# A change to a kernel

A Trainium2 kernel in raw Bass. Each change is traced through the code before it is run; then its result is given, and at the end why.

## The inputs

From the reference program:

~~~python
kernel_name = 'mk_flamingo_gated_d4_seqx_r8_96be85'
~~~

The reference program's inputs, by name, type and shape:

~~~text
x: float32 [4, 256, 256]
ctx_1024: float32 [4, 256, 128]
g_xattn: float32 [4]
g_ffn: float32 [4]
L0_xattn_Wq: float32 [128, 128]
L0_xattn_bq: float32 [128]
L0_xattn_Wk: float32 [128, 128]
L0_xattn_bk: float32 [128]
L0_ffn_gate_w: float32 [64, 256]
L0_ffn_w_gate: float32 [64, 256, 128]
L0_ffn_w_up: float32 [64, 256, 128]
L0_ffn_w_down: float32 [64, 128, 256]
L1_xattn_in_proj_w: float32 [256, 128]
L1_xattn_conv_w: float32 [256, 4]
L1_xattn_conv_b: float32 [256]
L1_xattn_x_proj_w: float32 [40, 256]
L1_xattn_dt_proj_w: float32 [256, 8]
L1_xattn_dt_proj_b: float32 [256]
L1_xattn_A_log: float32 [256, 16]
L1_xattn_D: float32 [256]
L1_ffn_A: float32 [64, 16, 256]
L1_ffn_B: float32 [64, 256, 16]
L1_ffn_W: float32 [256, 256]
L1_ffn_bias: float32 [256]
L2_xattn_Wq: float32 [256, 2048]
L2_xattn_Wk: float32 [128, 2048]
L2_xattn_Wv: float32 [128, 2048]
L2_xattn_Wo: float32 [2048, 256]
L2_xattn_gq: float32 [128]
L2_xattn_gk: float32 [128]
L2_ffn_Wr: float32 [8, 256]
L2_ffn_Wg: float32 [8, 176, 256]
L2_ffn_Wu: float32 [8, 176, 256]
L2_ffn_Wd: float32 [8, 256, 176]
L2_ffn_Wsg: float32 [352, 256]
L2_ffn_Wsu: float32 [352, 256]
L2_ffn_Wsd: float32 [256, 352]
L3_xattn_in_proj_w: float32 [256, 128]
L3_xattn_conv_w: float32 [256, 1, 4]
L3_xattn_conv_b: float32 [256]
L3_xattn_x_proj_w: float32 [40, 256]
L3_xattn_dt_proj_w: float32 [256, 8]
L3_xattn_dt_proj_b: float32 [256]
L3_xattn_A_log: float32 [256, 16]
L3_xattn_D: float32 [256]
L3_ffn_gate_w: float32 [32, 256]
L3_ffn_Wg: float32 [32, 256, 96]
L3_ffn_Wu: float32 [32, 256, 96]
L3_ffn_Wd: float32 [32, 96, 256]
L3_ffn_cWg: float32 [16, 256, 128]
L3_ffn_cWu: float32 [16, 256, 128]
L3_ffn_cWd: float32 [16, 128, 256]
~~~

## The kernel

This version passes the check below. Parts that the changes do not touch are left out, as marked.

~~~python
from contextlib import ExitStack
import concourse.bass as bass
from concourse import mybir
F32 = mybir.dt.float32
BF16 = mybir.dt.bfloat16
I32 = mybir.dt.int32
U32 = mybir.dt.uint32
ALU = mybir.AluOpType
ACT = mybir.ActivationFunctionType
AX_X = mybir.AxisListType.X
ds = bass.ds
P = 128
# ... lines 13 to 41 left out
def flamingo_kernel(nc, A, out):
    with ExitStack() as ctx:
# ... lines 44 to 62 left out
        def area(at, *shape):
# ... lines 64 to 70 left out
            elif len(shape) == 3:
# ... lines 72 to 222 left out
        DI, DS, DR, DC = 256, 16, 8, 4
        HC = DI // P
        NB = 4
        GB = DS // NB
        GROUPS = B * GB * HC
# ... lines 228 to 328 left out
        def ssm_in_act(act, m):
            if m:
                act.wait_ge(s_ssm_sum, GROUPS)
# ... lines 332 to 341 left out
        def ssm_in_dve(dve, m):
            if m:
                dve.wait_ge(s_ssm_sum, GROUPS)
# ... lines 345 to 417 left out
        def ssm_dt_part(dve, m, c, part):
# ... lines 419 to 427 left out
            elif part == 2:
                dve_link(V.tensor_tensor(s, e, t, ALU.mult))
                dve_link(V.tensor_tensor(w, s, s, ALU.mult))
            elif part == 3:
                dve_link(V.tensor_scalar(t, w, c4, None, ALU.mult))
                horner(c3)
            elif part == 4:
                horner(c2)
                horner(c1)
            elif part == 5:
# ... lines 438 to 441 left out
        def ssm_load_sp(sp, m, b, g):
            n = m * B * GB + b * GB + g
            sp.wait_ge(s_ssm_in, HC * (n - 1))
            sp.wait_ge(s_ssm_hC, HC * (n - 1))
            if g == 0 and isinstance(b, int) and b == 0:
                sp.wait_ge(s_sp_bc, 16 * (m + 1))
                sp.wait_ge(s_sp_done, m + 1)
            for k in range(2):
                ssm_row_sp(sp, m, b, g, k)
# ... lines 451 to 454 left out
        def ssm_act(act, m, b, j):
            g, c = j // HC, j % HC
            q = m * GROUPS + b * GB * HC + j
            if j == 0 and isinstance(b, int) and b == 0:
                act.wait_ge(s_A, 1)
                act.wait_ge(s_sp_done, m + 1)
            if not (isinstance(b, int) and m == 0 and b == 0 and j < 2):
                act.wait_ge(s_ssm_h, q - 1)
                act.sem_inc(s_ssm_go, 1)
            for n in range(NB):
                last = nc.scalar.activation(ssm_decay[:, j % 2, n * S + 1:(n + 1) * S], ssm_delta[:, c, ds(b * S + 1, S - 1)],
                                            ACT.Exp, scale=ssm_A[:, m, c, NB * g + n:NB * g + n + 1])
            last.then_inc(s_ssm_decay, 1)
        def ssm_in_product(dve, m, b, j):
            g, c = j // HC, j % HC
            q = m * GROUPS + b * GB * HC + j
            turns = (m * B + b) * (GB // 2) + g // 2
            dve.wait_ge(s_ssm_B[g % 2], turns * 16 + 16)
            if not (isinstance(b, int) and m == 0 and b == 0 and j < 1):
                dve.wait_ge(s_ssm_h, q)
            nc.vector.tensor_tensor(ssm_in.rearrange("p (n l) -> p n l", n=NB),
                                    ssm_B[:, g % 2, :].rearrange("p (n l) -> p n l", n=NB),
                                    ssm_du[:, c, ds(b * S, S)].unsqueeze(1).to_broadcast([P, NB, S]),
                                    ALU.mult).then_inc(s_ssm_in, 1)
        def ssm_scan(dve, m, b, j):
            q = m * GROUPS + b * GB * HC + j
            dve.wait_ge(s_ssm_in, q + 1)
            dve.wait_ge(s_ssm_decay, q + 1)
            if not (isinstance(b, int) and m == 0 and b == 0 and j < 2):
                dve.wait_ge(s_ssm_hC, q - 1)
            nc.vector.tensor_tensor_scan(ssm_h[:, j % 2, :], ssm_decay[:, j % 2, :], ssm_in, 0.0,
                                         ALU.mult, ALU.add).then_inc(s_ssm_h, 1)
        def ssm_dve(dve, m, b, j, pool=False):
            ssm_in_product(dve, m, b, j)
            ssm_scan(dve, m, b, j)
# ... lines 490 to 493 left out
        def ssm_hC(eng, ops, m, b, j):
            g = j // HC
            q = m * GROUPS + b * GB * HC + j
            turns = (m * B + b) * (GB // 2) + g // 2
            eng.wait_ge(s_ssm_h, q + 1)
            eng.wait_ge(s_ssm_C[g % 2], turns * 16 + 16)
            if not (isinstance(b, int) and b == 0 and j < 2):
                eng.wait_ge((s_ssm_sum, s_ssm_red)[m], b * GB * HC + (j - 1))
            ops.tensor_tensor(ssm_hC_buf[:, j % 2, :], ssm_h[:, j % 2, :], ssm_C[:, g % 2, :], ALU.mult).then_inc(s_ssm_hC, 1)
        def ssm_pe(pe, m, b, j):
            g, c = j // HC, j % HC
            q = m * GROUPS + b * GB * HC + j
# ... lines 506 to 508 left out
            for n in range(NB):
                last = nc.tensor.matmul(bank[6 + c][:, 0:S], ident[:, :], ssm_hC_buf[:, j % 2, n * S:(n + 1) * S],
                                        start=(g == 0 and n == 0), stop=(g == GB - 1 and n == NB - 1))
            last.then_inc(s_ssm_sum, 1)
        def ssm_out_pool(pool, m, b, j):
            c = j % HC
            q = b * GB * HC + j
            ssm_hC(pool, nc.gpsimd, m, b, j)
            pool.wait_ge(s_ssm_hC, m * GROUPS + q + 1)
            add = nc.gpsimd.tensor_tensor
            both = ssm_hC_buf[:, j % 2, 0:2 * S]
            add(both, both, ssm_hC_buf[:, j % 2, 2 * S:4 * S], ALU.add).then_inc(s_ssm_half[0], 1)
            after(pool, s_ssm_half, q + 1)
            parts = ssm_hC_buf[:, j % 2, 0:S], ssm_hC_buf[:, j % 2, S:2 * S]
            acc = ssm_acc[:, c, :]
            if j < HC:
                after(pool, s_ssm_red_y, b * HC)
                add(acc, parts[0], parts[1], ALU.add).then_inc(s_ssm_red, 1)
            else:
                pool.wait_ge(s_ssm_red, q - 1)
                add(acc, acc, parts[0], ALU.add).then_inc(s_ssm_some[0], 1)
                after(pool, s_ssm_some, b * (GB - 1) * HC + (j - HC + 1))
                add(acc, acc, parts[1], ALU.add).then_inc(s_ssm_red, 1)
        def ssm_out_dve(dve, m, b):
            for c in range(HC):
                dve.wait_ge(s_ssm_red, b * GB * HC + (GB - 1) * HC + c + 1)
                row = ssm_y[:, m, ds(b, 1), c, :].rearrange("p a l -> p (a l)")
                nc.vector.tensor_tensor(row, row, ssm_acc[:, c, :], ALU.add).then_inc(s_ssm_red_y, 1)
        def ssm_sum_dve(dve, m, b):
            dve.wait_ge(s_ssm_sum, m * GROUPS + (b + 1) * GB * HC)
# ... lines 539 to 815 left out
        todo = [w for c in range(HC) for w in f0_work[c]] + [("group", q // TURN, q % TURN) for q in range(GROUPS)]
# ... lines 817 to 846 left out
        def f0_sp(sp):
# ... lines 848 to 874 left out
            for n in range(PAIRS):
# ... lines 876 to 889 left out
                for b, j in f0_groups[n]:
                    g = b * GB + j // HC + 2
                    if j % HC == HC - 1 and g < B * GB:
                        ssm_load_sp(sp, 0, g // GB, g % GB)
# ... lines 894 to 1000 left out
        def f0_act_eng(act):
# ... lines 1002 to 1042 left out
            for n in range(PAIRS):
# ... lines 1044 to 1050 left out
                for b, j in f0_groups[n]:
                    ssm_act(act, 0, b, j)
# ... lines 1053 to 1310 left out
            nc.gpsimd.memset(ones_col[:, :], 1.0).then_inc(s_ones, 1)
            pool.wait_ge(s_l1_ld, 16 * 6)
            pool.wait_ge(s_gate, 1)
            pool_link(nc.gpsimd.tensor_tensor(l1_bias[:, :], l1_bias[:, :], tanh_g[:, 1, 1:2].to_broadcast([P, D]), ALU.mult))
            pool.wait_ge(s_y, 4 * NT)
            nc.gpsimd.tensor_tensor(x[:, :, :], x[:, :, :], l1_bias[:, :].unsqueeze(1).to_broadcast([P, NT, D]),
                                    ALU.add).then_inc(s_ones, 1)
            for i in range(NT):
                pool.wait_ge(s_l1_v, i + 1)
                if i >= 2:
                    pool.wait_ge(s_l1_Pt, i - 1)
                if i < 2:
                    pool.wait_ge(s_l1_prep, len(l1_groups))
                nc.gpsimd.tensor_tensor(l1_P[:, i % 2, :].rearrange("p (a r) -> p a r", r=R1),
                                        l1_mask[:, i % 2, :].unsqueeze(2).to_broadcast([P, A1, R1]),
                                        l1_v[:, i % 2, :].unsqueeze(1).to_broadcast([P, A1, R1]),
                                        ALU.mult).then_inc(s_l1_P, 1)
        H, HB = 16, 4
        L2_SCALE_EPS = EPS * P
        at = l1_free + 2 * AR + K1 * A1
        x_wq = area(at, 2, HD * P); at += 2 * HD * P
        x_wk = area(at, 2, P); at += 2 * P
        x_wv = area(at, 2, P); at += 2 * P
        x_wo = area(at, 2, D); at += 2 * D
        x_wvT = area(at, P); at += P
        x_M = area(at, 2, D); at += 2 * D
        x_ctx = area(at, NT, C); at += NT * C
        x_kT = area(at, 2, T); at += 2 * T
        x_qT = area(at, 2, T); at += 2 * T
        x_qsq = area(at, T); at += T
        x_P = area(at, 2, TPB * S); at += 2 * TPB * S
        x_PT = area(at, 2, TPB * S); at += 2 * TPB * S
        x_OT = area(at, 2, S); at += 2 * S
        assert at <= SSM_AT, (at, SSM_AT)
        x_k = area(0, 2 * NT, P)
        x_ksq = area(2 * NT * P, NT, P)
        ssm_acc = area(3 * NT * P, HC, S)
        assert 3 * NT * P + HC * S <= l1_free + 2 * AR + K1 * A1
        x_gqk = sb("x_gqk", [P, 2])
        x_kss = sb("x_kss", [P, NT])
        x_kve = sb("x_kve", [P, NT])
        x_rk = sb("x_rk", [P, NT])
        x_qve = sb("x_qve", [P, NT])
        x_rq = sb("x_rq", [P, 2, NT])
        x_top = sb("x_top", [P, 2, TPB])
        x_nb = sb("x_nb", [P, 2, TPB])
        x_sum = sb("x_sum", [P, B, TPB])
        x_inv = sb("x_inv", [P, B, TPB])
        s_x_g = sem("s_x_g")
        s_x_gqk = sem("s_x_gqk")
        s_x_w = [sem(f"s_x_w{r}") for r in range(2)]
        s_x_wo_ld = sem("s_x_wo_ld")
        s_x_wk = [(s_f0_w[4 + r], 48 * PAIRS // WRING) for r in range(2)]
        s_x_vo = [(s_f0_w[6 + r], 48 * PAIRS // WRING) for r in range(2)]
        (s_x_K, s_x_Kc, s_x_ksq, s_x_kve, s_x_rk, s_x_khat, s_x_kt, s_x_kTc, s_x_q, s_x_qc, s_x_qsq, s_x_ss,
         s_x_qve, s_x_rq, s_x_S, s_x_top, s_x_max, s_x_exp, s_x_inv, s_x_M, s_x_Pt, s_x_PTc, s_x_O, s_x_Oc, s_x_wo,
         s_x_add) = (sem("s_x_" + n) for n in (
             "K Kc ksq kve rk khat kt kTc q qc qsq ss qve rq S top max exp inv M Pt PTc O Oc wo add").split())
        s_x_vT, s_x_vTc, s_x_Mc = (s_l0_energy, B), (s_l0_attT, B), (s_l0_attTp, B)
        s_ssm_half, s_ssm_some = (s_l0_out, B), (s_l0_att, B)
        def after(eng, sem_, value):
            if not (isinstance(value, int) and value <= 0):
                if isinstance(sem_, tuple):
# ... lines 1374 to 1381 stand in the diff
            sp.dma_start(x_gqk[:, 0:1], A["L2_xattn_gq"].rearrange("(p a) -> p a", a=1)).then_inc(s_x_g, 16)
            sp.dma_start(x_gqk[:, 1:2], A["L2_xattn_gk"].rearrange("(p a) -> p a", a=1)).then_inc(s_x_g, 16)
            wq = A["L2_xattn_Wq"].rearrange("(h p) n -> p h n", h=HD)
            sp.wait_ge(s_l1_prep, len(l1_groups))
            sp.wait_ge(s_f0_x, B)
            def load_k(g, r):
                sp.dma_start(x_wk[:, r, :], A["L2_xattn_Wk"][:, ds(g * P, P)]).then_inc(s_x_wk[r][0], 16)
            def load_q(g, r):
                sp.dma_start(x_wq[:, r, :].rearrange("p (h n) -> p h n", h=HD), wq[:, :, ds(g * P, P)]).then_inc(s_x_w[r], 16)
            def load_vo(g, r):
                sp.dma_start(x_wv[:, r, :], A["L2_xattn_Wv"][:, ds(g * P, P)]).then_inc(s_x_vo[r][0], 16)
                sp.dma_start(x_wo[:, r, :], A["L2_xattn_Wo"][ds(g * P, P), :]).then_inc(s_x_vo[r][0], 16)
            for g in range(2):
                load_k(g, g)
                load_q(g, g)
                load_vo(g, g)
            sp.wait_ge(s_x_K, 1)
            sp.dma_start(x_ctx, A["ctx_1024"].rearrange("b (h p) c -> p (b h) c", p=P)).then_inc(s_x_g, 16)
            def head(i, k):
                h = i * HB + k
                if beyond(h + 2):
                    return
                sp.wait_ge(s_x_K, 2 * h + 2)
                load_k(h + 2, k % 2)
                sp.wait_ge(s_x_q, 2 * h + 2)
                load_q(h + 2, k % 2)
                sp.wait_ge(s_x_M, h + 1)
                load_vo(h + 2, k % 2)
# ... lines 1410 to 1421 stand in the diff
                for p in range(2):
                    if p == 0:
                        after(pe, s_x_vTc, g)
                    else:
                        after(pe, s_x_Mc, g)
                    for t in range(4):
                        last = nc.tensor.matmul(bank[banks[p]][:, t * P:(t + 1) * P],
                                                ctxT[:, (4 * p + t) * P:(4 * p + t + 1) * P], x_wk[:, r, :], start=True, stop=True)
                    last.then_inc(s_x_K, 1)
            def queries(g, r, n, turns):
                if n == 0:
                    pe.wait_ge(s_x_w[r], turns * 16 + 16)
                    after(pe, s_x_qve, g)
                else:
                    pe.wait_ge(s_x_qc, 2 * g + 1)
                for c in range(HD):
                    last = nc.tensor.matmul(bank[2][:, :], x_wq[:, r, c * P:(c + 1) * P],
                                            yT[:, c, n * HALF:(n + 1) * HALF], start=(c == 0), stop=(c == HD - 1))
                last.then_inc(s_x_q, 1)
            def wv_turn(g, r, turns):
                after(pe, s_x_vo[r], turns * 32 + 32)
                after(pe, s_x_kTc, 2 * g - 1)
                nc.tensor.transpose(bank[0][:, 0:P], x_wv[:, r, :], ident[:, :]).then_inc(s_x_vT[0], 1)
            def wv_wo(g, r):
                after(pe, s_x_vTc, g + 1)
                after(pe, s_x_kTc, 2 * g)
                nc.tensor.matmul(bank[1][:, 0:D], x_wvT, x_wo[:, r, :], start=True, stop=True).then_inc(s_x_M, 1)
            def square_sums(g):
                pe.wait_ge(s_x_qsq, 2 * g + 2)
                for t in range(NT):
                    last = nc.tensor.matmul(bank[2][:, t:t + 1], x_qsq[:, t * P:(t + 1) * P], ones_col[:, :],
                                            start=True, stop=True)
                last.then_inc(s_x_ss, 1)
            def keys_turn(g, r):
                pe.wait_ge(s_x_khat, g + 1)
                for n in range(2):
                    if beyond(g + 1):
                        if n:
                            after(pe, s_x_Mc, g + 1)
                    else:
                        pe.wait_ge(s_x_Kc, 2 * (g + 1) + n + 1)
                    for t in range(4):
                        last = nc.tensor.transpose(bank[n][:, t * P:(t + 1) * P], x_k[:, NT * r + 4 * n + t, :], ident[:, :])
                    last.then_inc(s_x_kt, 1)
            def piece(i, k, b):
                h = i * HB + k
                r, turns = (k + 1) % 2, i * (HB // 2) + (k + 1) // 2
                if beyond(h + 1):
                    if b == 0:
                        pe.wait_ge(s_x_kTc, 2 * H)
                    if b < 3:
                        g_turn_pe(pe, b, (0, 1))
                    return
                if b == 0:
                    wv_turn(h + 1, r, turns)
                    queries(h + 1, r, 1, turns)
                elif b == 1:
                    square_sums(h + 1)
                    wv_wo(h + 1, r)
                elif b == 2:
                    if not beyond(h + 2):
                        keys(h + 2, k % 2, (0, 1), i * (HB // 2) + (k + 2) // 2)
                else:
                    keys_turn(h + 1, r)
                    if not beyond(h + 2):
                        queries(h + 2, k % 2, 0, i * (HB // 2) + (k + 2) // 2)
# ... lines 1488 to 1523 left out
            def step(i, k, b, ago=2):
                h = i * HB + k
                s = i * (HB * B) + (k * B + b)
# ... lines 1527 to 1542 left out
            for h in range(H):
                for b in range(B):
                    step(h // HB, h % HB, b, ago=min(h * B + b, 2))
            end = H * B
            turned(end - 1, B - 1)
            project_out(end - 2, H - 1, (H - 1) % 2, B - 2)
            mixed(end - 1, B - 1)
            project_out(end - 1, H - 1, (H - 1) % 2, B - 1)
        def x_act(act):
# ... lines 1552 to 1561 left out
                    last = nc.scalar.activation(x_ksq[:, t, :], x_k[:, NT * r + t, :], ACT.Square,
                                                accum_out=x_kss[:, t:t + 1])
                last.then_inc(s_x_ksq, 1)
            def queries_copy(g, r, n):
                act.wait_ge(s_x_q, 2 * g + n + 1)
                after(act, s_x_S, 4 * g - (4 if n else 6))
                nc.scalar.copy(x_qT[:, r, n * HALF:(n + 1) * HALF], bank[2][:, :]).then_inc(s_x_qc, 1)
                act.wait_ge(s_x_qc, 2 * g + n + 1)
                after(act, s_x_ss, g)
                nc.scalar.activation(x_qsq[:, n * HALF:(n + 1) * HALF], x_qT[:, r, n * HALF:(n + 1) * HALF],
                                     ACT.Square).then_inc(s_x_qsq, 1)
            def wv_copy(g):
                after(act, s_x_vT, g + 1)
                after(act, s_x_M, g)
                nc.scalar.copy(x_wvT, bank[0][:, 0:P]).then_inc(s_x_vTc[0], 1)
            def wv_wo_copy(g, r):
                act.wait_ge(s_x_M, g + 1)
                after(act, s_x_wo, 4 * g - 4)
                nc.scalar.activation(x_M[:, r, :], bank[1][:, 0:D], ACT.Copy,
                                     scale=tanh_g[:, 0, 2:3]).then_inc(s_x_Mc[0], 1)
            def keys_turn_copy(g, r):
                if isinstance(g, int) and g == 0:
                    act.wait_ge(s_x_gqk, 1)
                for n in range(2):
                    act.wait_ge(s_x_kt, 2 * g + n + 1)
                    after(act, s_x_S, 4 * g - 4)
                    nc.scalar.activation(x_kT[:, r, n * HALF:(n + 1) * HALF], bank[n][:, :], ACT.Copy,
                                         scale=x_gqk[:, 0:1]).then_inc(s_x_kTc, 1)
            def piece(i, k, b):
                h = i * HB + k
                r = (k + 1) % 2
                if beyond(h + 1):
                    if b < 3:
                        g_turn_act(act, b, (0, 1))
                    return
                if b == 0:
                    wv_copy(h + 1)
                    queries_copy(h + 1, r, 1)
                    if h >= 0 if isinstance(h, int) else True:
                        keys_squares(h + 1, r, 1)
                elif b == 1:
                    wv_wo_copy(h + 1, r)
                elif b == 2:
                    if not beyond(h + 2):
                        keys_copy(h + 2, k % 2, (0, 1))
                else:
                    keys_turn_copy(h + 1, r)
                    if not beyond(h + 2):
                        queries_copy(h + 2, k % 2, 0)
                        keys_squares(h + 2, k % 2, 0)
            def turned_copy(s, b):
                act.wait_ge(s_x_Pt, s + 1)
                after(act, s_x_O, s - 1)
                nc.scalar.copy(x_PT[:, b % 2, :], bank[6][:, :]).then_inc(s_x_PTc, 1)
            def step(i, k, b, first=False):
                s = i * (HB * B) + (k * B + b)
                if not first:
                    turned_copy(s - 1, (b - 1) % B)
                act.wait_ge(s_x_max, s + 1)
                after(act, s_x_Pt, s - 1)
                for t in range(TPB):
                    last = nc.scalar.activation(x_P[:, b % 2, t * S:(t + 1) * S], bank[4 + b % 2][:, t * S:(t + 1) * S], ACT.Exp,
                                                bias=x_nb[:, b % 2, t:t + 1], scale=x_rq[:, k % 2, TPB * b + t:TPB * b + t + 1],
                                                accum_out=x_sum[:, b, t:t + 1])
# ... lines 1626 to 1632 stand in the diff
            norm_act(act, 3)
            queries_copy(0, 0, 0)
            for b in range(B):
                piece(0, -1, b)
            for h in range(H):
                for b in range(B):
                    step(h // HB, h % HB, b, first=(h == 0 and b == 0))
            turned_copy(H * B - 1, B - 1)
        def x_dve(dve):
            V = nc.vector
            norm_dve(dve, 4)
            dve.wait_ge(s_x_g, 48)
            V.tensor_tensor(x_gqk[:, 0:1], x_gqk[:, 0:1], x_gqk[:, 1:2], ALU.mult).then_inc(s_x_gqk, 1)
            def krms(g):
                dve.wait_ge(s_x_ksq, 2 * g + 2)
                after(dve, s_x_rk, g)
                V.tensor_scalar(x_kve[:, :], x_kss[:, :], 1.0 / P, EPS, ALU.mult, ALU.add).then_inc(s_x_kve, 1)
            def qrms(g):
                dve.wait_ge(s_x_ss, g + 1)
                after(dve, s_x_rq, g)
                V.tensor_scalar(x_qve[:, :], bank[2][:, 0:NT], L2_SCALE_EPS, None, ALU.add).then_inc(s_x_qve, 1)
            def inverse(s, b):
                dve.wait_ge(s_x_exp, s + 1)
                V.reciprocal(x_inv[:, b, :], x_sum[:, b, :]).then_inc(s_x_inv, 1)
            def mixed_copy(s, b):
                dve.wait_ge(s_x_O, s + 1)
                after(dve, s_x_wo, s - 1)
                V.tensor_copy(x_OT[:, b % 2, :], bank[7][:, 0:S]).then_inc(s_x_Oc, 1)
            def add(s, b):
                dve.wait_ge(s_x_wo, s + 1)
                dve.wait_ge(s_x_inv, s + 1)
                after(dve, s_x_add, s)
                for t in range(TPB):
                    row = x[:, TPB * b + t, :]
                    last = V.scalar_tensor_tensor(out=row, in0=bank[3][:, t * D:(t + 1) * D], scalar=x_inv[:, b, t:t + 1], in1=row,
                                                  op0=ALU.mult, op1=ALU.add)
                last.then_inc(s_x_add, 1)
            def step(i, k, b, ago=2):
                h = i * HB + k
                s = i * (HB * B) + (k * B + b)
                par = b % 2
                if b == 0:
                    dve.wait_ge(s_x_rq, h + 1)
                dve.wait_ge(s_x_S, s + 1)
                after(dve, s_x_exp, s - 1)
                V.tensor_reduce(x_top[:, par, :], bank[4 + par][:, :].rearrange("p (t n) -> p t n", t=TPB), AX_X, ALU.max,
                                negate=True).then_inc(s_x_top, 1)
                dve.wait_ge(s_x_top, s + 1)
                for t in range(TPB):
                    last = V.tensor_scalar(x_nb[:, par, t:t + 1], x_top[:, par, t:t + 1],
                                           x_rq[:, k % 2, TPB * b + t:TPB * b + t + 1], None, ALU.mult)
                last.then_inc(s_x_max, 1)
# ... lines 1685 to 1701 stand in the diff
            late = [(1, part) for part in range(L1_PARTS - 7, 7)]
            for c, part in late[0:3]:
                ssm_dt_part(dve, 1, c, part)
            qrms(0)
            for c, part in late[3:]:
                ssm_dt_part(dve, 1, c, part)
            ssm_dt_done(dve)
            for h in range(H):
                for b in range(B):
                    step(h // HB, h % HB, b, ago=min(h * B + b, 2))
            end = H * B
            norm_stats(dve, range(0, TPB), s_x_add, end - 3)
            norm_stats(dve, range(TPB, 2 * TPB), s_x_add, end - 2)
            inverse(end - 1, B - 1)
            add(end - 2, B - 2)
            norm_stats(dve, range(2 * TPB, 3 * TPB), s_x_add, end - 1)
            mixed_copy(end - 1, B - 1)
            add(end - 1, B - 1)
            norm_stats(dve, range(3 * TPB, 4 * TPB), s_x_add, end)
        def x_pool(pool):
            def krms(g, r):
                pool.wait_ge(s_x_kve, g + 1)
                after(pool, s_x_khat, g)
                nc.gpsimd.tensor_tensor(x_rk[:, :], x_kve[:, :], minus_half[:, :], ALU.pow).then_inc(s_x_rk, 1)
                pool.wait_ge(s_x_rk, g + 1)
                rows = x_k[:, NT * r:NT * (r + 1), :]
                nc.gpsimd.tensor_tensor(rows, rows, x_rk[:, :].unsqueeze(2).to_broadcast([P, NT, P]),
                                        ALU.mult).then_inc(s_x_khat, 1)
            def qrms(g, r):
                pool.wait_ge(s_x_qve, g + 1)
                after(pool, s_x_exp, 4 * g - 4)
                nc.gpsimd.tensor_tensor(x_rq[:, r, :], x_qve[:, :], minus_half[:, :], ALU.pow).then_inc(s_x_rq, 1)
            def head(i, k, final=False):
                h = i * HB + k
# ... lines 1736 to 1742 stand in the diff
                head(h // HB, h % HB, final=(h == H - 1))
        E2, F2, FS2, K2 = 8, 176, 352, 2
        RC = E2 * F2 // P
        g_rows = [P] * RC + [min(P, FS2 - i * P) for i in range(-(-FS2 // P))]
        GC = len(g_rows)
        g_T = area(0, 3, 3 * D)
        g_raw = area(l1_free, 3, 3 * D)
        at = l1_free + 3 * 3 * D
        g_wbc = area(at, 3, T); at += 3 * T
        g_sg = area(at, 2, HALF); at += 2 * HALF
        g_m = area(at, HALF); at += HALF
        g_hT = area(at, 4, HALF); at += 4 * HALF
        assert 3 * 3 * D <= 3 * NT * P and at <= SSM_AT
        g_p = sb("g_p", [P, NT, E2])
        g_top = sb("g_top", [P, NT])
        g_sum = sb("g_sum", [P, NT])
        g_best = sb("g_best", [P, NT, 8])
        g_idx = sb("g_idx", [P, NT, 8], U32)
        g_idxf = sb("g_idxf", [P, NT, 8])
        g_eq = sb("g_eq", [P, NT, 2, E2])
        g_w = sb("g_w", [P, NT, E2])
        g_wT = ssm_y[0:E2, 0, :, :, :].rearrange(
            "p b c l -> p (b c l)")[:, 0:T]
        w_rows = nc.dram_tensor("w_rows", [E2, T], F32, kind="Internal").ap()
        def wait(eng, signal, value):
            eng.wait_ge(signal[0], signal[1] + value)
        s_g_pt = (s_l1_pt, len(l1_groups))
        s_g_prep = (s_l1_prep, len(l1_groups))
        s_g_logit = (s_l1_vec, NT)
        s_g_exp = (s_l1_mv, NT)
        s_g_top = (s_l1_sq, NT)
        s_g_w = (s_l1_v, NT)
        s_g_wt = (s_l1_Pt, NT)
        s_g_wT = (s_l1_PT, NT)
        s_g_rows = (s_x_g, 48)
        s_g_gu = (s_l1_P, NT)
        s_g_sg = (s_x_ksq, 2 * H)
        s_g_h = (s_x_Kc, 2 * H)
        s_g_d = (s_l1_out, NT)
        s_g_x = (s_l1_x, NT)
        s_g_raw = [(s_f0_w[r], 48 * PAIRS // WRING) for r in range(3)]
        s_g_bc = [(s_f0_w[3], 48 * PAIRS // WRING), (s_x_wo_ld, 0), (s_f0_w[4], 48 * PAIRS // WRING + 16 * H // 2)]
        g_spans = []
        for e in range(E2):
            f = e * F2
            while f < (e + 1) * F2:
                stop = min((f // P + 1) * P, (e + 1) * F2)
                g_spans.append((f // P, f % P, stop - f // P * P, e))
                f = stop
        SH = GC - RC
        g_order = list(range(RC, GC)) + list(range(RC))
        g_steps = [(n, k) for n in range(2) for k in range(SH)] + [(n, k) for k in range(SH, GC) for n in range(2)]
        STEPS = 2 * GC
        def g_spans_of(c):
            return [s[1:] for s in g_spans if s[0] == c]
        def g_raw_count(k):
            return sum(2 + max(1, len(g_spans_of(g_order[j]))) for j in range(k % 3, k + 1, 3))
        def g_bc_count(m):
            return sum(len(g_spans_of(j)) for j in range(m % 3, m + 1, 3))
        def g_turn_at(k):
            return k + 1 if k < 6 else 2 * k - 4
        def g_load_sp(sp, k):
            c, r = g_order[k], k % 3
            rows, loaded = g_rows[c], s_g_raw[r][0]
            raw = g_raw[:, r, :]
            for w, kind in enumerate("gu"):
                if c < RC:
                    src = A["L2_ffn_W" + kind].rearrange("e f d -> (e f) d")[c * P:(c + 1) * P, :]
                else:
                    src = A["L2_ffn_Ws" + kind][(c - RC) * P:(c - RC) * P + rows, :]
                sp.dma_start(raw[0:rows, w * D:(w + 1) * D], src).then_inc(loaded, 16)
            raw_d = raw[:, 2 * D:3 * D].rearrange("p (h f) -> p h f", h=HD)
            if c >= RC:
                src = A["L2_ffn_Wsd"].rearrange("(h p) f -> p h f", p=P)[:, :, (c - RC) * P:(c - RC) * P + rows]
                sp.dma_start(raw_d[:, :, 0:rows], src).then_inc(loaded, 16)
            for p0, p1, e in g_spans_of(c):
                f0 = c * P + p0 - e * F2
                src = A["L2_ffn_Wd"].rearrange("e (h p) f -> p h e f", p=P)[:, :, e, f0:f0 + p1 - p0]
                sp.dma_start(raw_d[:, :, p0:p1], src).then_inc(loaded, 16)
        def g_turn_pe(pe, k, banks):
            r, rows = k % 3, g_rows[g_order[k]]
            wait(pe, s_g_raw[r], 16 * g_raw_count(k))
            if k:
                wait(pe, s_g_prep, k)
            for j in range(4):
                nc.tensor.transpose(bank[banks[0]][:, j * rows:(j + 1) * rows],
                                    g_raw[0:rows, r, j * P:(j + 1) * P], ident[0:rows, 0:rows])
            for j in range(HD):
                last = nc.tensor.transpose(bank[banks[1]][0:rows, j * P:(j + 1) * P],
                                           g_raw[:, r, 2 * D + j * P:2 * D + j * P + rows], ident[:, :])
            last.then_inc(s_g_pt[0], 1)
        def g_turn_act(act, k, banks):
            r, rows = k % 3, g_rows[g_order[k]]
# ... lines 1836 to 1842 stand in the diff
            share = 2 if t < 2 * SH else (2, 1, 1)[(t - 2 * SH) % 3]
            g_work[t], pending = pending[:share], pending[share:]
        assert not pending
        g_last = max(t for t in range(STEPS) if g_work[t])
        def g_group(q):
            return divmod(q, GB * HC)
        def g_sp(sp):
            for k in range(3, 6):
                wait(sp, s_g_pt, k - 2)
                g_load_sp(sp, k)
            scans = [q for t in range(STEPS) for what, q in g_work[t] if what == "product" and q % HC == 0]
            at = {q: t for t in range(STEPS) for what, q in g_work[t] if what == "product"}
            def scan_loads(t):
                while scans and at[scans[0]] <= t + 3:
                    b, j = g_group(scans.pop(0))
                    ssm_load_sp(sp, 1, b, j // HC)
            scan_loads(0)
            wait(sp, s_g_wT, 2)
            sp.dma_start(w_rows, g_wT[:, :]).then_inc(s_g_rows[0], 16)
            wait(sp, s_g_rows, 16)
            def rows_load(m):
                r = m % 3
                for p0, p1, e in g_spans_of(m):
                    sp.dma_start(g_wbc[p0:p1, r, :], w_rows[e:e + 1, :].to_broadcast([p1 - p0, T])
                                 ).then_inc(s_g_bc[r][0], 16)
            for m in range(3):
                rows_load(m)
            for t in range(SH, STEPS):
                for k in range(6, GC):
                    if g_turn_at(k - 3) == t:
                        wait(sp, s_g_pt, k - 2)
                        g_load_sp(sp, k)
                m, odd = divmod(t - 2 * SH - 2, 2)
                if m >= 0 and not odd and m + 3 < RC:
                    wait(sp, s_g_h, 2 * SH + 2 * m + 2)
                    rows_load(m + 3)
                scan_loads(t)
                if t == g_last + 1:
                    e_early_sp(sp)
        def g_pe(pe):
            wait(pe, s_g_prep, 3)
            logits = pair_logits(bank[6], E2, g_wrT)
            norm_pe(pe, 5, 4, logits)
            logits.last.then_inc(s_g_logit[0], 1)
            def gate_up(t):
                n, k = g_steps[t]
                rows = g_rows[g_order[k]]
                wait(pe, s_g_prep, max(k + 1, *(j + 1 for j in range(GC) if j < SH or g_turn_at(j) <= t - 2)))
                if t >= 2:
                    wait(pe, s_g_h, t - 1)
                for w in range(2):
                    for h in range(HD):
                        at = (2 * w + h) * rows
                        last = nc.tensor.matmul(bank[2 * (t % 2) + w][0:rows, :], g_T[:, k % 3, at:at + rows],
                                                yT[:, h, n * HALF:(n + 1) * HALF], start=(h == 0), stop=(h == HD - 1))
                last.then_inc(s_g_gu[0], 1)
            def down(t):
                n, k = g_steps[t]
                rows = g_rows[g_order[k]]
                wait(pe, s_g_h, t + 1)
                for i in range(NT // 2):
                    last = nc.tensor.matmul(bank[4 + 2 * n + i // 2][:, i % 2 * D:(i % 2 + 1) * D],
                                            g_hT[0:rows, t % 4, i * P:(i + 1) * P], g_T[0:rows, k % 3, 2 * D:3 * D],
                                            start=(k == 0 and i % 2 == 0), stop=(k == GC - 1),
                                            skip_group_check=True)
                last.then_inc(s_g_d[0], 1)
            gate_up(0)
            for t in range(STEPS):
                if t + 1 < STEPS:
                    gate_up(t + 1)
                for k in range(SH, GC):
                    if g_turn_at(k) == t:
                        wait(pe, s_g_h, t + 1)
                        g_turn_pe(pe, k, (2 * (t % 2), 2 * (t % 2) + 1))
                if t == SH:
                    wait(pe, s_g_wT, 2)
                down(t)
                if t == SH - 1:
                    wait(pe, s_g_w, 1)
                    for q in range(2):
                        for i in range(4):
                            last = nc.tensor.transpose(bank[6 + q][0:E2, i * P:(i + 1) * P], g_w[:, 4 * q + i, :], ident[:, :])
                    last.then_inc(s_g_wt[0], 1)
        def g_act(act):
            norm_act(act, 4)
            wait(act, s_g_top, 1)
            nc.scalar.activation(g_p[:, :, :], g_p[:, :, :], ACT.Exp).then_inc(s_g_exp[0], 1)
            for t in range(STEPS):
                rows = g_rows[g_order[g_steps[t][1]]]
                wait(act, s_g_gu, t + 1)
                if t >= 2:
                    wait(act, s_g_h, t - 1)
                nc.scalar.activation(g_sg[0:rows, t % 2, :], bank[2 * (t % 2)][0:rows, :], ACT.Silu).then_inc(s_g_sg[0], 1)
                for k in range(SH, GC):
                    if g_turn_at(k) == t - 1:
                        g_turn_act(act, k, (2 * ((t - 1) % 2), 2 * ((t - 1) % 2) + 1))
                if t == SH:
                    wait(act, s_g_wt, 1)
                    for q in range(2):
                        nc.scalar.copy(g_wT[:, q * HALF:(q + 1) * HALF], bank[6 + q][0:E2, :]).then_inc(s_g_wT[0], 1)
                for what, q in (g_work[t + 1] if t + 1 < STEPS else []):
                    if what == "product":
                        ssm_act(act, 1, *g_group(q))
        def g_pool(pool):
            for q in range(XG, GROUPS):
                ssm_out_pool(pool, 1, *g_group(q))
        def g_dve(dve):
            V = nc.vector
            dve.wait_ge(s_x_add, H * B)
            norm_dve(dve, 5)
            wait(dve, s_g_logit, 1)
            logits = bank[6][:, 0:NT * E2].rearrange("p (i e) -> p i e", i=NT)
# ... lines 1955 to 1961 stand in the diff
            dve_link(V.tensor_tensor(g_p[:, :, :], g_p[:, :, :], g_sum[:, :].unsqueeze(2).to_broadcast([P, NT, E2]), ALU.mult))
            for i in range(NT):
                last = V.max(g_best[:, i, :], g_p[:, i, :])
            dve_link(last)
            for i in range(NT):
                last = V.max_index(g_idx[:, i, :], g_best[:, i, :], g_p[:, i, :])
            dve_link(last)
            dve_link(V.tensor_copy(g_idxf[:, :, :], g_idx[:, :, :]))
            for i in range(NT):
                last = V.tensor_tensor(g_eq[:, i, :, :], iota_e[:, 0:E2].unsqueeze(1).to_broadcast([P, K2, E2]),
                                       g_idxf[:, i, 0:K2].unsqueeze(2).to_broadcast([P, K2, E2]), ALU.is_equal)
            dve_link(last)
            dve_link(V.tensor_tensor(g_w[:, :, :], g_eq[:, :, 0, :], g_eq[:, :, 1, :], ALU.add))
            V.tensor_tensor(g_w[:, :, :], g_w[:, :, :], g_p[:, :, :], ALU.mult).then_inc(s_g_w[0], 1)
            def add(n):
                wait(dve, s_g_d, STEPS - 1 + n)
                for i in range(2):
                    rows = x[:, 4 * n + 2 * i:4 * n + 2 * i + 2, :].rearrange("p a n -> p (a n)")
                    V.scalar_tensor_tensor(out=rows, in0=bank[4 + 2 * n + i][:, :], scalar=tanh_g[:, 1, 2:3], in1=rows,
                                           op0=ALU.mult, op1=ALU.add).then_inc(s_g_x[0], 1)
                norm_stats(dve, range(4 * n, 4 * n + 4), s_g_x[0], s_g_x[1] + 2 * n + 2)
            for t in range(STEPS):
                n, k = g_steps[t]
                rows = g_rows[g_order[k]]
                wait(dve, s_g_sg, t + 1)
                if t >= 4:
                    wait(dve, s_g_d, t - 3)
                if t:
                    wait(dve, s_g_h, t)
                h = g_hT[0:rows, t % 4, :]
                if k < SH:
                    V.tensor_tensor(h, g_sg[0:rows, t % 2, :], bank[2 * (t % 2) + 1][0:rows, :], ALU.mult).then_inc(s_g_h[0], 1)
                else:
                    m = k - SH
                    if n == 0:
                        wait(dve, s_g_bc[m % 3], 16 * g_bc_count(m))
                    dve_link(V.tensor_tensor(g_m, g_sg[:, t % 2, :], bank[2 * (t % 2) + 1][:, :], ALU.mult))
                    V.tensor_tensor(h, g_m, g_wbc[:, m % 3, n * HALF:(n + 1) * HALF], ALU.mult).then_inc(s_g_h[0], 1)
                for what, q in g_work[t]:
                    if what == "product":
                        ssm_in_product(dve, 1, *g_group(q))
                    else:
                        ssm_scan(dve, 1, *g_group(q))
                    b, j = g_group(q)
                    if what == "scan" and j == HC - 1 and b > g_group(XG)[0]:
                        ssm_out_dve(dve, 1, b - 1)
                if t == g_last + 2:
                    ssm_out_dve(dve, 1, B - 1)
            add(0)
            add(1)
        E3, F3, K3, GROUP3 = 32, 96, 4, 2
        E3S, F3S, SMALL = E3 // GROUP3, 128, 0.05
        TILES = T * K3 // P + E3
        RUN = (T * K3 - E3) // P + E3
        assert TILES == E0 and F3S == P and RUN < TILES
        at = 0
        e_w = arena[:, at:at + E3 * HD * 2 * F3].rearrange(
            "p (e h n) -> p e h n", e=E3, h=HD); at += E3 * HD * 2 * F3
        e_cw = arena[:, at:at + E3S * HD * 2 * F3S].rearrange("p (e h n) -> p e h n", e=E3S, h=HD); at += E3S * HD * 2 * F3S
        e_wd = area(at, E3, D); at += E3 * D
        e_cwd = area(at, E3S, D); at += E3S * D
        assert at <= ARENA
        e_more = area(0, NT, D)
# ... lines 2025 to 2071 left out
        s_e_hTc = (s_x_O, H * B)
        s_e_st = [(sem(f"s_e_st{r}"), 0) for r in range(4)]
        s_e_ld = (s_x_w[0], 16 * H // 2)
# ... lines 2075 to 2468 left out
~~~

## The check

Each version is built for the chip and then run in the instruction-level simulator with its race detector on. The run must end, and the outputs must be finite and agree with the reference within bounds. A version can fail by a data race, a semaphore race, a deadlock, NaN or inf, wrong values, a read of memory that it has not written, or a refusal by the build. The simulator fills memory that was never written with NaN and refuses most reads of bytes that still belong to an earlier tile.

## Change 1, to the kernel above

~~~diff
--- before.py
+++ after.py
@@ -1374,8 +1374,11 @@
                     eng.wait_ge(sem_[0], sem_[1] + value)
                 else:
                     eng.wait_ge(sem_, value)
-        def x_group(h):
-            return divmod(h, GB * HC)
+        XG = GROUPS - 1
+        def x_main(h):
+            return divmod(2 * h, GB * HC)
+        def x_extra(h):
+            return divmod(2 * h - 1, GB * HC)
         def beyond(g):
             return isinstance(g, int) and g >= H
         def x_sp(sp):
@@ -1410,12 +1413,12 @@
             for g in range(3):
                 g_load_sp(sp, g)
             for h in range(H):
-                if h and h % HC == 0:
-                    b, j = x_group(h)
-                    ssm_load_sp(sp, 1, b, j // HC)
-                head(h // HB, h % HB)
                 if h == 0:
                     ssm_load_sp(sp, 1, 0, 0)
+                head(h // HB, h % HB)
+                if h + 1 < H:
+                    b, j = x_main(h + 1)
+                    ssm_load_sp(sp, 1, b, j // HC)
         def x_pe(pe):
             def keys(g, r, banks, turns):
                 after(pe, s_x_wk[r], turns * 16 + 16)
@@ -1626,7 +1629,9 @@
                 last.then_inc(s_x_exp, 1)
                 piece(i, k, b)
                 if b == 1:
-                    ssm_act(act, 1, *x_group(i * HB + k))
+                    ssm_act(act, 1, *x_main(i * HB + k))
+                if b == 3 and not beyond(i * HB + k + 1):
+                    ssm_act(act, 1, *x_extra(i * HB + k + 1))
             keys_copy(0, 0, (4, 5))
             keys_squares(0, 0, 0)
             keys_squares(0, 0, 1)
@@ -1685,17 +1690,19 @@
                 if ago >= 1:
                     inverse(s - 1, (b - 1) % B)
                 if b == 2:
-                    ssm_in_product(dve, 1, *x_group(h))
+                    ssm_in_product(dve, 1, *x_main(h))
                 elif b == 3:
-                    ssm_scan(dve, 1, *x_group(h))
+                    ssm_scan(dve, 1, *x_main(h))
+                elif h:
+                    (ssm_in_product, ssm_scan)[b](dve, 1, *x_extra(h))
                 if ago >= 2:
                     add(s - 2, (b - 2) % B)
                 if b == 1 and not beyond(h + 1):
                     krms(h + 1)
                 if b == 2 and not beyond(h + 1):
                     qrms(h + 1)
-                if b == 1 and h and x_group(h)[1] == 0:
-                    ssm_out_dve(dve, 1, x_group(h)[0] - 1)
+                if b == 0 and h >= 2 and x_extra(h - 1)[1] == GB * HC - 1:
+                    ssm_out_dve(dve, 1, x_extra(h - 1)[0])
                 if ago >= 1:
                     mixed_copy(s - 1, (b - 1) % B)
             krms(0)
@@ -1736,7 +1743,9 @@
                 if not final:
                     krms(h + 1, (k + 1) % 2)
                     qrms(h + 1, (k + 1) % 2)
-                ssm_out_pool(pool, 1, *x_group(h))
+                if h:
+                    ssm_out_pool(pool, 1, *x_extra(h))
+                ssm_out_pool(pool, 1, *x_main(h))
             krms(0, 0)
             qrms(0, 0)
             for h in range(H):
@@ -1836,7 +1845,6 @@
             wait(act, s_g_pt, k + 1)
             nc.scalar.copy(g_T[:, r, 0:4 * rows], bank[banks[0]][:, 0:4 * rows])
             nc.scalar.copy(g_T[0:rows, r, 2 * D:3 * D], bank[banks[1]][0:rows, 0:D]).then_inc(s_g_prep[0], 1)
-        XG = H
         g_work = [[] for t in range(STEPS)]
         pending = [(what, q) for q in range(XG, GROUPS) for what in ("product", "scan")]
         for t in range(1, STEPS):
@@ -1955,7 +1963,6 @@
             dve_link(V.tensor_reduce(g_top[:, :], logits, AX_X, ALU.max))
             V.tensor_tensor(g_p[:, :, :], logits, g_top[:, :].unsqueeze(2).to_broadcast([P, NT, E2]),
                             ALU.subtract).then_inc(s_g_top[0], 1)
-            ssm_out_dve(dve, 1, g_group(XG)[0] - 1)
             wait(dve, s_g_exp, 1)
             dve_link(V.tensor_reduce(g_sum[:, :], g_p[:, :, :], AX_X, ALU.add))
             dve_link(V.reciprocal(g_sum[:, :], g_sum[:, :]))
~~~

### Trace

1. The diff, hunk by hunk.
 - `x_group` is replaced by `XG = GROUPS - 1`, `x_main(h)` (group 2h) and `x_extra(h)` (group 2h-1).
 - SP: `ssm_load_sp(sp, 1, 0, 0)` moves ahead of `head(0)`. Each later head loads the rows of `x_main(h + 1)` after itself (`ssm_B`, `ssm_C`).
 - ACT: main decay at b == 1, extra decay for h+1 at b == 3 (`s_ssm_decay`, `s_ssm_go`).
 - DVE: main product and scan at b = 2, 3; extra product and scan at b = 0, 1; `ssm_out_dve` moves to b == 0 under a new condition.
 - Pool: extra, then main, in each head.
 - `XG = H` is removed before `g_work`.
 - `g_dve`: one `ssm_out_dve` is removed.

2. Constants. The cross-attention steps index b up to 3, and `h // HB` with HB = 4 walks H = 16 heads, so B = 4. GB = DS // NB = 4 and HC = 2, so GROUPS = 4 * 4 * 2 = 32. XG goes from 16 to 31. Main covers groups 0, 2, ..., 30; extra covers 1, 3, ..., 29. Group 31 alone remains for the g phase, so every group is covered once.

3. Order of products and scans. DVE does q0 at (h 0, b 2/3), q1 at (1, 0/1), q2 at (1, 2/3), and so on to q29 at (15, 0/1) and q30 at (15, 2/3). At h = 0 the `elif h:` branch skips b 0 and 1, as it should. ACT does q0 at (0,1), q1 at (0,3), q2 at (1,1), ..., q29 at (14,3), q30 at (15,1); at h = 15 `beyond(16)` stops the extra. Both sequences ascend by one, so counts such as `dve.wait_ge(s_ssm_decay, q + 1)` keep their meaning.

4. Can ACT and DVE block each other? ACT's main(h), at (h,1), waits `s_ssm_h` for 2h-1 scans, the last of which is main(h-1), done on DVE at (h-1,3). ACT's extra(h), at (h-1,3), waits for 2h-2 scans, the last extra(h-1), done at (h-1,1). Both precede the DVE work that uses the decay, so there is no cycle.

5. SP rows. The load for group h+1 waits for 32 + 2h in `s_ssm_in` and `s_ssm_hC`, which means q = 2h-1 is finished: the last user of slot (h+1) % 2. That product runs at DVE (h,0) and its hC runs in Pool's head h after `qrms(h + 1)`. Does this starve the PE? `qrms(h + 1)` needs `square_sums(h + 1)` at PE (h,1). The weights for h+1 come from head(h-1) and those for h+2 from head(h), both issued before this wait. The consumer, main(h+1), is at (h+1,2). At h = 0, weights 0 and 1 are preloaded, and the prologue through `ssm_dt_done` needs no more of them. This closes on the printed waits; the body of `ssm_row_sp` is left out.

6. Accumulator handover. Pool's main(4) is q8 with j = 0, and it waits `s_ssm_red_y` >= 2. DVE supplies that at (5,0): `x_extra(4)` is q7, j = 7, b = 0. That call waits `s_ssm_red` >= 8, made by Pool's extra(4), which comes before main(4) in head 4. DVE's earlier wait in (5,0), `s_x_rq` >= 6, is met by `qrms(5)`, earlier still in head 4. h = 9 and h = 13 repeat this for batches 1 and 2. No circle forms, and `ssm_acc` is not overwritten before it is read. The call removed from `g_dve` is replaced by the one at h = 13.

7. Pool's counts. `ssm_hC` for q waits for q-1 `s_ssm_red` increments, which come from Pool itself in ascending order. Scan q waits for `s_ssm_hC` of q-2: for main(h) that is main(h-1) in head h-1, and for extra(h) it is extra(h-1). These close as well.

8. The g phase. RC = 8 * 176 // 128 = 11, FS2 = 352 gives three more rows, so GC = 14, SH = 3 and STEPS = 28. `pending` now holds two items, product 31 and scan 31. The loop starts at t = 1, where `share = 2 if t < 2 * SH` gives 2, so `g_work[1]` takes both and `pending` is empty. Hence `g_last = 1`.

9. Uses of that list. ACT at t = 0 reads `g_work[1]` and issues the decay for q31. DVE at t = 1 does its product and scan. The scan condition `b > g_group(XG)[0]` is 3 > 3, false, so no early output. At t = g_last + 2 = 3 DVE runs `ssm_out_dve(dve, 1, 3)`, which waits `s_ssm_red` >= 32, met by Pool's q31. In `g_sp`, `scans` keeps only even q, so it is empty; group 15's rows were already loaded after head(14). These fit.

10. Does `g_last` have another user? `g_sp` ends its loop with `if t == g_last + 1:` and `e_early_sp(sp)`, inside `for t in range(SH, STEPS):`. That loop runs t = 3 to 27, while g_last + 1 is now 2. The test is never true, so the call is never issued. Before the change there were 32 items: ten go at t = 1 to 5, and the other 22 at 2, 1, 1 per step from t = 6 end at t = 21 or 22, well inside the range. The call was then made.

11. What the missing call costs. The body of `e_early_sp` is in left-out lines. Its name and its sp argument make it the queue's early DMAs for the next layer's experts, and the semaphore for such loads (`s_e_ld`) is declared for that phase. A consumer waiting for their increments would be short by the missing transfers. The Trainium skill's page on debugging hangs names an unsatisfiable set of semaphore waits as a usual cause of a kernel hang. If some consumer did not wait, it would read unwritten bytes instead; a counted DMA wait is the likelier guard.

12. Weighing. The re-spaced groups in the x phase close by their counts. The skipped `e_early_sp` is certain on every schedule, because it is decided while the program is emitted. The forecast is that the third layer's engines wait for loads that never start, and the run ends as a deadlock; a read of unwritten memory is the second possibility.

Verdict before the run: it deadlocks (chance of passing: 4 in 100).

### Result

The version deadlocked.

~~~text
DeadlockException: Deadlock detected!
simulate(): machine quiescent with 16 timeline(s) still parked — deadlock:
  core 0 I-12223: parked on SemWait { wait: SyncWait { sync_type: semaphore, id: 213, ant_name: Some("s_x_w0"), wait_mode: sem_ge_imm, wait_value: Some(352), wait_reg: None }, receive_overhead_ns: 12 }
  core 0 I-1709: parked on SemWait { wait: SyncWait { sync_type: semaphore, id: 179, ant_name: Some("s_f0_T"), wait_mode: sem_ge_imm, wait_value: Some(33), wait_reg: None }, receive_overhead_ns: 8 }
  core 0 I-4651: parked on SemWait { wait: SyncWait { sync_type: semaphore, id: 213, ant_name: Some("s_x_w0"), wait_mode: sem_ge_imm, wait_value: Some(352), wait_reg: None }, receive_overhead_ns: 8 }
  core 0 I-584: parked on SemWait { wait: SyncWait { sync_type: semaphore, id: 249, ant_name: Some("s_e_st0"), wait_mode: sem_ge_imm, wait_value: Some(256), wait_reg: None }, receive_overhead_ns: 0 }
[cut]
~~~

## Trying a fix

Steps 8 to 10 found it: `g_last` fell from 21 to 1, so `t == g_last + 1` asks for 2 in a loop starting at `SH`, 3. The parked waits on `s_x_w0` (352) and `s_e_st0` (256) likely need those omitted DMAs; the message is cut. The call needs a reachable step.

~~~diff
--- before.py
+++ after.py
@@ -1886,5 +1886,5 @@
                     rows_load(m + 3)
                 scan_loads(t)
-                if t == g_last + 1:
+                if t == max(g_last + 1, 2 * (SH + RC - 3)):
                     e_early_sp(sp)
         def g_pe(pe):
~~~

The bound is 2 * (3 + 11 - 3) = 22, the step at which the version before the change made the call, after the last `rows_load` and every `g_load_sp`. The queue therefore keeps its old order, and group 31 ends long before. The DVE test `t == g_last + 2` is reachable at 3. What remains is a race in the denser groups or a left-out user of `g_last` or `XG`, which the deadlock may have hidden; both seem unlikely. Chance of passing: 87 in 100.

The patched version passed the check.

The run confirms that an emitted `e_early_sp(sp)` ends the deadlock, though the body behind the cause's "likely need those omitted DMAs" is not printed (the patched version was not run on a chip). The patch cures the fault and keeps all of the change. A call straight after the `g_sp` loop would also be emitted; no run tested it.

## Why change 1 failed

A call placed by equality is lost when its step precedes the loop that tests it; the rule comes from the code. Before the change the longer work list kept that step inside the range, and nothing else guaranteed the call. The Trainium skill names an unsatisfiable set of semaphore waits as a cause of kernel hangs. A chip would lack the same instructions and would hang as well (not run).

The trace in hindsight. The forecast was right, and step 10 decided it. The result and the patched version's pass bear out step 11, which guessed at an unprinted body: the missing call ended in parked counted waits, not in a reported read of unwritten bytes.

Step 1: "Each later head loads the rows of `x_main(h + 1)`" is false, since head 15 loads none and head 0 loads `x_main(1)` too; heads 0 to 14 do. "Pool: extra, then main, in each head" is false for head 0, where `if h:` leaves only main.

Step 6: "The call removed from `g_dve` is replaced by the one at h = 13" is false. The old XG was 16, so that call was for batch 2 - 1 = 1; its replacement is at h = 9, where `x_extra(8)` is q15.

Step 10: "end at t = 21 or 22" is loose. Ten items, then twenty over t = 6 to 20, leave two for t = 21.

To carry over. When a change alters the length of a work list, recompute every index derived from its end, such as `g_last`, and check that each equality test on it still falls inside the range of the loop that holds the test, above all where the guarded call emits loads that others wait for.
